# A change to a kernel

A Trainium2 kernel in raw Bass. Each change is traced through the code before it is run; then its result is given, and at the end why.

## The inputs

From the reference program:

~~~python
kernel_name = 'mk_prb_d1_jaxref_r4_bb15a5'
~~~

The reference program's inputs, by name, type and shape:

~~~text
L0_attn_x: float32 [2, 2048, 256]
L0_attn_w_down_q: float32 [128, 256]
L0_attn_w_down_kv: float32 [128, 256]
L0_attn_w_up_q: float32 [1024, 128]
L0_attn_w_up_k: float32 [1024, 128]
L0_attn_w_up_v: float32 [1024, 128]
L0_attn_w_out: float32 [256, 1024]
L0_attn_ln_scale: float32 [256]
L0_attn_ln_bias: float32 [256]
L0_ffn_router_w: float32 [256, 16]
L0_ffn_w_gate_up: float32 [16, 256, 512]
L0_ffn_w_down: float32 [16, 256, 256]
~~~

## The kernel

This version passes the check below. Parts that the changes do not touch are left out, as marked.

~~~python
from contextlib import ExitStack
import concourse.bass as bass
import numpy as np
from concourse import mybir
ALU = mybir.AluOpType
ACT = mybir.ActivationFunctionType
AX = mybir.AxisListType
F32 = mybir.dt.float32
F32R = mybir.dt.float32r
U32 = mybir.dt.uint32
P = 128
B, S, D = 2, 2048, 256
H, DH = 16, 64
E, F = 16, 256
LATENT = 128
TOKENS = B * S
TILES = TOKENS // P
CH = 512
CT = CH // P
KD = D // P
KT = S // P
QC = S // CH
EPS = 1e-5
SCALE = 1.0 / 8.0
PAIRS = B * H // 2
CHOICES = 2
SLOT_TILES = 80
assert SLOT_TILES >= CHOICES * TOKENS // P + E - 1
def need(eng, semaphore, value):
    if isinstance(value, int) and value <= 0:
        return
    eng.wait_ge(semaphore, value)
def within(n, total):
    return not isinstance(n, int) or 0 <= n < total
class Memory:
    def __init__(self, nc, ctx):
        self.nc, self.ctx = nc, ctx
    def sb(self, name, shape, dtype=F32):
        return self.ctx.enter_context(self.nc.sbuf_tensor(name, shape, dtype))
    def bank(self, name):
        return self.ctx.enter_context(self.nc.psum_tensor(name, [P, CH], F32))
    def sem(self, name):
        return self.ctx.enter_context(self.nc.semaphore(name))
def phase_norm(nc, x, wdq, wdkv, wuv, router, ln_scale, ln_bias, identity, iota, earlier, iota_tiles,
               v_scratch, xn_scratch, acc_scratch, slot_rows, cT, slots, weights, tile_expert):
    chunks = TOKENS // CH
    with ExitStack() as ctx:
# ... lines 48 to 73 left out
        ident = m.sb("ident", [P, P])
# ... lines 75 to 128 left out
        def rolled(eng, step):
            for n in range(4):
                step(n // 2, n % 2)
            with eng.Fori(2, chunks // 2) as i:
                for u in range(2):
                    step(i, u)
            step(chunks // 2, 0)
# ... lines 136 to 350 left out
        def _(pe):
            pe.wait_ge(weights_in, 16 * 10)
            def router_logits(n, v):
                need(pe, routed_out, n - 1)
                pe.wait_ge(evac_x, KD * n)
                for j in range(CT):
                    for k in range(KD):
                        mm = nc.tensor.matmul(c_bank[0][:, j * E:(j + 1) * E], xnT_c[v][:, k, j * P:(j + 1) * P],
# ... lines 359 to 366 left out
            def step(i, u):
# ... lines 368 to 374 left out
                if within(n - 1, chunks):
                    need(pe, routed_out, n if last else n - 1)
                    pe.wait_ge(evac_h, KD * n)
                    for c, w in enumerate((wdq_sb, wdkv_sb)):
                        for k in range(KD):
                            mm = nc.tensor.matmul(c_bank[c][:, :], w[:, k, :], hT_c[v][:, k, :], start=(k == 0), stop=(k == KD - 1))
                        mm.then_inc(latent, 1)
                if within(n, chunks):
                    for which, (src, done, evac) in enumerate(((xn[u], norm1, evac_x), (xn2[u], norm2, evac_h))):
                        pe.wait_ge(done, CT * (n + 1))
                        for k in range(KD):
                            need(pe, evac, KD * (n - 1) + k + 1)
                            for j in range(CT):
                                mm = nc.tensor.transpose(t_bank[2 * which + k][:, j * P:(j + 1) * P],
                                                         src[:, j, k * P:(k + 1) * P], ident[:, :])
                            mm.then_inc(turned, 1)
                if within(n - 1, chunks):
# ... lines 392 to 396 left out
                    for j in range(CT):
                        for half in range(2):
                            need(pe, v_out, VN * (n - 1) + 2 * (j - 1) + half + 1)
                            nc.tensor.matmul(v_bank[half][:, :], c_c[v][:, 1, j * P:(j + 1) * P],
                                             wuv_sb[:, half * CH:(half + 1) * CH], start=True, stop=True).then_inc(v_done, 1)
            rolled(pe, step)
def phase_experts(nc, w_gu, w_dn, w_qk, cos_t, sin_t, identity, xn_scratch, slot_rows, y_rows, qk_scratch,
                  cT, slots, tile_expert):
    PER = 16
# ... lines 406 to 408 left out
    with ExitStack() as ctx:
# ... lines 410 to 413 left out
        ident = m.sb("ident2", [P, P])
# ... lines 415 to 437 left out
        w_in = [m.sem(f"w_in{u}") for u in range(2)]
# ... lines 439 to 458 left out
        def rolled(eng, step):
            def turn(i, tiles):
                for j in range(PER):
                    step(PER * i + j, i, j, tiles)
            turn(0, False)
            with eng.Fori(1, FIRST // PER) as i:
                turn(i, False)
            turn(FIRST // PER, True)
            with eng.Fori(FIRST // PER + 1, STEPS // PER - 1) as i:
                turn(i, True)
            turn(STEPS // PER - 1, True)
            for j in range(3):
                step(STEPS + j, STEPS // PER, j, True)
# ... lines 472 to 474 left out
        def _(sp):
            def load_pair(pair, u):
                sp.dma_start(qk_sb[u][:, :, :], w_qk[pair % (H // 2)]).then_inc(w_in[u], 16)
# ... lines 478 to 483 left out
            sp.dma_start(ident[:, :], identity).then_inc(tables_in, 16)
            def step(s, i, j, tiles):
                u = j // 8 % 2
                f = s - FIRST
                if tiles and isinstance(f, int) and f == 0:
                    for n in range(STAGES):
                        sp.wait_ge(scattered[n], 16 * CHOICES * TILES // STAGES)
                    load_rows(0, i, j)
                    load_rows(1, i, j + 1)
                if within(s, STEPS):
                    if j % 8 == 2 and (not isinstance(i, int) or 2 * i + u + 1 < PAIRS):
                        need(sp, pr_done, 16 * (2 * i + u))
                        sp.sem_inc(passed2, 1)
                        load_pair(2 * i + u + 1, 1 - u)
                    at = slice(CH * (j % 4), CH * (j % 4 + 1))
                    sp.wait_ge(hi_done, s + 1)
                    sp.dma_start(qk_scratch[2 * i + u][:, 2 * (j % 8 // 4), at], hi[j % 2][:, :].bitcast(F32)).then_inc(stored[j % 2], 16)
                    sp.wait_ge(lo_done, s + 1)
                    sp.dma_start(qk_scratch[2 * i + u][:, 2 * (j % 8 // 4) + 1, at], lo[j % 2][:, :].bitcast(F32)).then_inc(stored[j % 2], 16)
                if tiles and within(f, SLOT_TILES) and within(f + 2, SLOT_TILES):
                    load_rows(f + 2, i, j)
                if tiles and within(f - 3, SLOT_TILES):
                    sp.wait_ge(y_set, f - 2)
                    sp.dma_start(y_rows.rearrange("(t p) d -> t p d", p=P)[f - 3], y[(j - 3) % 2][:, :]).then_inc(y_kept[(j - 3) % 2], 16)
# ... lines 508 to 512 left out
        def _(pe):
            def step(s, i, j, tiles):
# ... lines 515 to 520 left out
                if within(s, STEPS):
                    if j % 8 == 0:
                        pe.wait_ge(w_in[u], 16 * (i + 1))
# ... lines 524 to 531 left out
                if within(f, SLOT_TILES):
# ... lines 533 to 535 left out
                    for k in range(KD):
                        mm = nc.tensor.transpose(xt_bank[:, P * k:P * (k + 1)], rows[j % 2][:, P * k:P * (k + 1)], ident[:, :])
                    mm.then_inc(xt_done, 1)
                if within(f - 2, SLOT_TILES):
                    pe.wait_ge(gated_set, f - 1)
                    need(pe, gt_set, f - 2)
                    for k in range(F // P):
                        mm = nc.tensor.transpose(gt_bank[:, P * k:P * (k + 1)], gated[j % 2][:, P * k:P * (k + 1)], ident[:, :])
                    mm.then_inc(gt_done, 1)
                if within(f - 1, SLOT_TILES):
# ... lines 546 to 548 left out
                    for k in range(KD):
                        mm = nc.tensor.matmul(gu_bank[(j - 1) % 2][:, :], rowsT[(j - 1) % 2][:, k, :],
                                              gu_sb[:, bass.ds(gu_expert, 1), k, :].rearrange("p e f -> p (e f)"),
                                              start=(k == 0), stop=(k == KD - 1))
                    mm.then_inc(g_done, 1)
                if within(f - 3, SLOT_TILES):
                    pe.wait_ge(gt_set, f - 2)
                    need(pe, y_set, f - 3)
                    for k in range(F // P):
                        mm = nc.tensor.matmul(y_bank[:, 0:D], gatedT[(j - 3) % 2][:, k, :],
                                              dn_sb[:, bass.ds(dn_expert, 1), k, :].rearrange("p e d -> p (e d)"),
                                              start=(k == 0), stop=(k == F // P - 1))
                    mm.then_inc(y_done, 1)
            rolled(pe, step)
        @block.scalar
        def _(act):
            act.wait_ge(tables_in, 48)
            act.wait_ge(w_in[0], 16)
            def step(s, i, j, tiles):
                f = s - FIRST
                if not tiles and (not isinstance(i, int) or i > 0) and j % 2 == 0:
                    e = PER // 2 * (i - 1) + j // 2
                    act.dma_start(gu_sb[:, bass.ds(e, 1), :, :], w_gu[:, bass.ds(e, 1), :, :]).then_inc(experts_in, 16)
                    act.dma_start(dn_sb[:, bass.ds(e, 1), :, :], w_dn[:, bass.ds(e, 1), :, :]).then_inc(experts_in, 16)
                if within(s - 1, STEPS):
# ... lines 574 to 577 left out
                    nc.scalar.activation(hi[v][:, :], rot[v][:, :], ACT.Copy).then_inc(hi_done, 1)
                if tiles and within(f - 2, SLOT_TILES):
                    act.wait_ge(gt_done, f - 1)
                    need(act, y_done, f - 3)
                    nc.scalar.activation(gatedT[j % 2][:, :, :], gt_bank[:, 0:F].rearrange("p (k t) -> p k t", t=P), ACT.Copy).then_inc(gt_set, 1)
# ... lines 583 to 588 left out
        def _(dve):
            dve.wait_ge(tables_in, 48)
            def step(s, i, j, tiles):
                f = s - FIRST
                if within(s, STEPS):
                    need(dve, rot_done, s - 1)
                    at = slice(CH * (j % 4), CH * (j % 4 + 1))
                    for n, (out, table) in enumerate(((by_cos[j % 2], cos_sb), (by_sin[j % 2], sin_sb))):
                        dve.wait_ge(pr_done, 2 * s + n + 1)
                        nc.vector.tensor_tensor(out[:, :], pr_bank[n][:, :], table[:, at], ALU.mult).then_inc(mul_done, 1)
# ... lines 599 to 603 left out
                if tiles and within(f, SLOT_TILES):
                    dve.wait_ge(xt_done, f + 1)
                    need(dve, g_done, f - 1)
                    nc.vector.tensor_copy(rowsT[j % 2][:, :, :], xt_bank[:, 0:D].rearrange("p (k t) -> p k t", t=P)).then_inc(xt_set, 1)
                if within(s, STEPS):
# ... lines 609 to 611 left out
                    nc.vector.tensor_tensor(rot[j % 2][:, :], by_cos[j % 2][:, :], by_sin[j % 2][:, :], ALU.add).then_inc(rot_done, 1)
                if tiles and within(f - 1, SLOT_TILES):
                    dve.wait_ge(silu_done, f)
                    need(dve, gt_done, f - 2)
                    nc.vector.tensor_tensor(gated[(j - 1) % 2][:, :], silu[(j - 1) % 2][:, :], gu_bank[(j - 1) % 2][:, F:2 * F], ALU.mult
                                            ).then_inc(gated_set, 1)
                if tiles and within(f - 3, SLOT_TILES):
                    dve.wait_ge(y_done, f - 2)
                    need(dve, y_kept[(j - 3) % 2], 16 * uses(i, j - 3))
                    nc.vector.tensor_copy(y[(j - 3) % 2][:, :], y_bank[:, 0:D]).then_inc(y_set, 1)
            rolled(dve, step)
        @block.gpsimd
        def _(pool):
            def scatter(n):
                u = n % STAGES
                pool.wait_ge(staged[u], 16 * (n // STAGES + 1))
                for t in range(CT):
                    for choice in range(CHOICES):
                        at = CT * n + t
                        nc.gpsimd.indirect_dma_start(slot_rows, bass.IndirectOffsetOnAxis(ap=slots[:, choice, at:at + 1], axis=0),
                                                     stage[u][:, t, :], None).then_inc(scattered[u], 16)
            for n in range(TILES // CT):
                u = n % STAGES
                if n >= STAGES:
                    pool.wait_ge(scattered[u], 16 * CHOICES * CT * (n // STAGES))
                pool.dma_start(stage[u][:, :, :], xn_scratch[n].rearrange("(j p) d -> p j d", p=P)).then_inc(staged[u], 16)
                if n > 0:
# ... lines 639 to 691 stand in the diff
        rsum_set = m.sem("rsum_set")
        norm_done = m.sem("norm_done")
        op_done = m.sem("op_done")
        acc_done3 = m.sem("acc_done3")
        out_done = m.sem("out_done")
        acc_in = m.sem("acc_in")
        slot_set = m.sem("slot_set")
        fetched = [m.sem(f"fetched{n}") for n in range(CHOICES)]
# ... lines 700 to 767 stand in the diff
            out_t = out.rearrange("(t p) d -> p t d", p=P)
            for n in range(B * QC):
                last = GROUPS // B * (n // QC + 1) - QC + n % QC
                tiles = slice(CT * n, CT * (n + 1))
                sp.wait_ge(acc_done3, 2 * (last + 1))
                sp.wait_ge(mixed, CHOICES * CT * (n + 1))
                sp.dma_start(out_t[:, tiles, :], acc[:, tiles, :]).then_inc(out_done, 16)
# ... lines 775 to 975 stand in the diff
        return nc.dram_tensor(name, shape, F32).ap()
    v_scratch = scratch("v_scratch", (TOKENS // CH, P, H, CT, DH))
    qk_scratch = scratch("qk_scratch", (PAIRS, P, 4, S))
    xn_scratch = scratch("xn_scratch", (TOKENS // CH, CH, D))
    acc_scratch = scratch("acc_scratch", (P, TILES, D))
    slot_rows = scratch("slot_rows", (SLOT_TILES * P, D))
    y_rows = scratch("y_rows", (SLOT_TILES * P, D))
    with ExitStack() as ctx:
        slots = ctx.enter_context(nc.sbuf_tensor("slots", [P, CHOICES, TILES], U32))
        weights = ctx.enter_context(nc.sbuf_tensor("weights", [P, CHOICES, TILES], F32))
        with ExitStack() as inner:
            cT = inner.enter_context(nc.sbuf_tensor("cT", [P, 2, TOKENS], F32))
            tile_expert = inner.enter_context(nc.sbuf_tensor("tile_expert", [1, SLOT_TILES], mybir.dt.int32))
            phase_norm(nc, x, wdq, wdkv, wuv, router, ln_scale, ln_bias, identity, iota, earlier, iota_tiles,
                       v_scratch, xn_scratch, acc_scratch, slot_rows, cT, slots, weights, tile_expert)
            phase_experts(nc, w_gu, w_dn, w_qk, cos_t, sin_t, identity, xn_scratch, slot_rows, y_rows, qk_scratch,
                          cT, slots, tile_expert)
        phase_attention(nc, identity, row_mask, w_out, qk_scratch, v_scratch, acc_scratch, y_rows, slots, weights, out)
def rotary_tables():
    inv_freq = 1.0 / 10000.0 ** (np.arange(0, DH, 2, dtype=np.float32) / DH)
    freqs = np.outer(np.arange(S, dtype=np.float32), inv_freq)
    cos = np.concatenate([np.cos(freqs), np.cos(freqs)], -1)[:, ::2]
    sin = np.concatenate([np.sin(freqs), np.sin(freqs)], -1)[:, ::2]
    c, s = cos.T.astype(np.float32), sin.T.astype(np.float32)
# ... lines 1000 to 1039 left out
~~~

## The check

Each version is built for the chip and then run in the instruction-level simulator with its race detector on. The run must end, and the outputs must be finite and agree with the reference within bounds. A version can fail by a data race, a semaphore race, a deadlock, NaN or inf, wrong values, a read of memory that it has not written, or a refusal by the build. The simulator fills memory that was never written with NaN and refuses most reads of bytes that still belong to an earlier tile.

## Change 1, to the kernel above

~~~diff
--- before.py
+++ after.py
@@ -639,53 +639,65 @@
                     scatter(n - 1)
             scatter(TILES // CT - 1)
 def phase_attention(nc, identity, row_mask, w_out, qk_scratch, v_scratch, acc_scratch, y_rows, slots, weights, out):
-    CHUNKS = PAIRS * 8
-    GROUPS = CHUNKS // 2
-    PER = 16
-    ST = 16
-    KM = DH + CT
-    Q_LOAD, K_LOAD, V_LOAD = 6 * 16, 4 * 16, 10 * 16
+    GROUPS = PAIRS * QC
+    BATCH = 2
+    BATCHES = KT // BATCH
+    PER = 2 * QC * BATCHES
+    TOTAL = GROUPS * BATCHES
+    LEAD = BATCHES + 1
+    RING = 8
+    HALF = KT // 2
+    PAIRS_B = PAIRS // B
     ADDS = (6, 7)
     AFTER = ({0: 1, 1: 1, 3: 2, 4: 3, 5: 4, 6: 5, 7: 6}, {0: 1, 1: 2, 3: 3, 4: 4, 5: 5, 6: 6, 7: 7})
+    K_LOAD, V_LOAD = 16, 16 * QC
     with ExitStack() as ctx:
         m = Memory(nc, ctx)
-        q_hh = [m.sb(f"q_hh{u}", [P, S], F32R) for u in range(2)]
-        q_lm = [m.sb(f"q_lm{u}", [KM, S], F32R) for u in range(2)]
-        k_hl = [[m.sb(f"k_hl{w}{u}", [P, S], F32R) for u in range(2)] for w in range(2)]
-        k_h1 = [[m.sb(f"k_h1{w}{u}", [KM, S], F32R) for u in range(2)] for w in range(2)]
-        v_sb = [[m.sb(f"v_sb{w}{u}", [P, KT, DH]) for u in range(2)] for w in range(2)]
+        q_hl = m.sb("q_hl", [P, 2, S], F32R)
+        k_hl = [m.sb(f"k_hl{w}", [P, 2, S], F32R) for w in range(2)]
+        v_sb = [m.sb(f"v_sb{w}", [P, 2, KT, DH]) for w in range(2)]
         acc = m.sb("acc", [P, TILES, D])
         slot_now = [m.sb(f"slot_now{n}", [P, 1], U32) for n in range(CHOICES)]
         y_in = [m.sb(f"y_in{n}", [P, D]) for n in range(CHOICES)]
-        w_out_sb = m.sb("w_out_sb", [P, H // 2, D])
-        probs = m.sb("probs", [P, 8, CH])
+        w_pair = [m.sb(f"w_pair{w}", [P, D]) for w in range(2)]
+        probs = m.sb("probs", [P, 2 * RING, CH])
         pair_sum = m.sb("pair_sum", [P, 2, CH])
         sums = [m.sb(f"sums{n}", [P, 2, CH]) for n in range(2)]
+        o_raw = [m.sb(f"o_raw{n}", [P, CH]) for n in range(2)]
+        l_turned = m.sb("l_turned", [P, CH // 32, 32])
+        l_inv = m.sb("l_inv", [P, CH // 32])
         rsum = m.sb("rsum", [P, CH])
         normed = [m.sb(f"normed{n}", [P, CH]) for n in range(2)]
-        maxes = [m.sb(f"maxes{n}", [P, CT, 4]) for n in range(2)]
-        neg_max = [m.sb(f"neg_max{n}", [P, KM]) for n in range(2)]
+        maxes = [m.sb(f"maxes{n}", [P, 2, CT, 4]) for n in range(2)]
+        neg_max = m.sb("neg_max", [P, 2, DH])
+        row_max = [m.sb(f"row_max{n}", [P, CH], F32R) for n in range(2)]
         ident = m.sb("ident3", [P, P])
-        mask_sb = m.sb("mask_sb", [KM, CT, P])
-        ones_sb = m.sb("ones_sb", [P, DH])
-        s_bank = [m.bank(f"s_bank{n}") for n in range(2)]
-        a_bank = [m.bank(f"a_bank{n}") for n in range(2)]
-        o_bank = [m.bank(f"o_bank{n}") for n in range(2)]
-        m_bank = [m.bank(f"m_bank{n}") for n in range(2)]
+        mask_sb = m.sb("mask_sb", [P, CT, P])
+        ones_row = m.sb("ones_row", [P, P], F32R)
+        ones_sum = m.sb("ones_sum", [P, DH])
+        def wide(name, banks):
+            return ctx.enter_context(nc.psum_tensor(name, [P, banks, CH], F32))
+        s_bank = [wide(f"s_bank{n}", 2) for n in range(BATCH)]
+        a_bank = wide("a_bank", 2)
+        o_bank = m.bank("o_bank")
+        m_bank = m.bank("m_bank")
         consts_in = m.sem("consts_in")
         consts_set = m.sem("consts_set")
         blank_set = m.sem("blank_set")
+        mask_clear = m.sem("mask_clear")
         q_in = [m.sem(f"q_in{n}") for n in range(QC)]
         k_in = [m.sem(f"k_in{w}") for w in range(2)]
         v_in = [m.sem(f"v_in{w}") for w in range(2)]
+        w_in = [m.sem(f"w_in3_{w}") for w in range(2)]
         s_done = m.sem("s_done")
         exp_done = m.sem("exp_done")
         a_done = m.sem("a_done")
-        max_done = [m.sem(f"max_done{n}") for n in range(2)]
+        max_done = m.sem("max_done")
         negmax_set = m.sem("negmax_set")
         row_done = m.sem("row_done")
         row_set = m.sem("row_set")
         pv_done = m.sem("pv_done")
+        o_out = m.sem("o_out")
         pair_done = m.sem("pair_done")
         add_done = m.sem("add_done")
         l_done = m.sem("l_done")
@@ -700,68 +712,69 @@
         passed3, passed4 = m.sem("passed3"), m.sem("passed4")
         mixed = m.sem("mixed")
         block = ctx.enter_context(nc.Block())
-        def rolled(eng, chunk):
+        def rolled(eng, batch):
             def turn(i, cs):
                 for c in cs:
-                    chunk(PER * i + c, i, c)
-            turn(-1, (PER - 3, PER - 2, PER - 1))
+                    batch(PER * i + c, i, c)
+            turn(-1, range(PER - LEAD, PER))
             turn(0, range(PER))
-            with eng.Fori(1, CHUNKS // PER - 1) as i:
+            with eng.Fori(1, TOTAL // PER - 1) as i:
                 turn(i, range(PER))
-            turn(CHUNKS // PER - 1, range(PER))
-            turn(CHUNKS // PER, (0, 1))
-        def group(i, c):
-            return PER // 2 * i + c // 2
+            turn(TOTAL // PER - 1, range(PER))
+            turn(TOTAL // PER, range(BATCHES))
         def ahead(i, c, n):
             return i + (c + n) // PER, (c + n) % PER
+        def group(i, c):
+            return 2 * QC * i + c // BATCHES
         def adds(i, c, n):
-            return PER // 2 * sum(ADDS) * i + sum(ADDS) * (c // 2) + ADDS[0] * (c % 2) + AFTER[c % 2][n]
+            half = c * BATCH // HALF
+            return sum(ADDS) * (2 * QC * i + half // 2) + ADDS[0] * (half % 2) + AFTER[half % 2][n]
         @block.sync
         def _(sp):
             def load_q(pair, n):
                 at = slice(CH * n, CH * (n + 1))
-                for u in range(2):
-                    src = qk_scratch[pair][DH * u:DH * (u + 1), :, at]
-                    for dst, kind in ((q_hh[u][0:DH, at], 0), (q_hh[u][DH:P, at], 0), (q_lm[u][0:DH, at], 1)):
-                        sp.dma_start(dst.bitcast(F32), src[:, kind, :]).then_inc(q_in[n], 16)
+                sp.dma_start(q_hl[:, :, at].bitcast(F32), qk_scratch[pair][:, 0:2, at]).then_inc(q_in[n], 16)
             def load_k(pair, w):
-                for u in range(2):
-                    src = qk_scratch[pair][DH * u:DH * (u + 1), :, :]
-                    for half in range(2):
-                        sp.dma_start(k_hl[w][u][DH * half:DH * (half + 1), :].bitcast(F32), src[:, 2 + half, :]).then_inc(k_in[w], 16)
+                sp.dma_start(k_hl[w][:, :, :].bitcast(F32), qk_scratch[pair][:, 2:4, :]).then_inc(k_in[w], 16)
             def load_v(pair, w):
-                b, pair_of_b = pair // (H // 2), pair % (H // 2)
-                for u in range(2):
-                    sp.dma_start(k_h1[w][u][0:DH, :].bitcast(F32), qk_scratch[pair][DH * u:DH * (u + 1), 2, :]).then_inc(v_in[w], 16)
-                    for c in range(QC):
-                        sp.dma_start(v_sb[w][u][:, CT * c:CT * (c + 1), :],
-                                     v_scratch[QC * b + c][:, bass.ds(2 * pair_of_b + u, 1), :, :].rearrange("p h j d -> p (h j) d")
-                                     ).then_inc(v_in[w], 16)
+                b, pair_of_b = pair // PAIRS_B, pair % PAIRS_B
+                for c in range(QC):
+                    sp.dma_start(v_sb[w][:, :, CT * c:CT * (c + 1), :].rearrange("p h j d -> p h (j d)"),
+                                 v_scratch[QC * b + c][:, bass.ds(2 * pair_of_b, 2), :, :].rearrange("p h j d -> p h (j d)")
+                                 ).then_inc(v_in[w], 16)
+            def load_w(pair, w):
+                sp.dma_start(w_pair[w][:, :], w_out.rearrange("(h p) n -> h p n", p=P)[pair % PAIRS_B]).then_inc(w_in[w], 16)
             load_q(0, 0)
             load_k(0, 0)
-            load_q(0, 1)
             sp.dma_start(ident[:, :], identity).then_inc(consts_in, 16)
-            sp.dma_start(mask_sb[DH:KM, :, :], row_mask.rearrange("m (t q) -> m t q", q=P)).then_inc(consts_in, 16)
+            sp.wait_ge(mask_clear, 1)
+            sp.sem_inc(passed4, 1)
+            for u in range(2):
+                sp.dma_start(mask_sb[DH * u:DH * u + CT, :, :], row_mask.rearrange("m (t q) -> m t q", q=P)).then_inc(consts_in, 16)
+            for n in (1, 2, 3):
+                load_q(0, n)
             load_v(0, 0)
-            sp.dma_start(w_out_sb[:, :, :], w_out.rearrange("(h p) n -> p h n", p=P)).then_inc(consts_in, 16)
+            load_w(0, 0)
             sp.dma_start(acc[:, :, :], acc_scratch).then_inc(acc_in, 16)
-            for n in (2, 3):
-                load_q(0, n)
             load_k(1, 1)
             load_v(1, 1)
+            load_w(1, 1)
             def turn(i, last):
                 for w in range(2):
                     if last and w == 1:
                         return
                     for n in range(QC):
-                        sp.wait_ge(s_done, 16 * (PER * i + 8 * w + 2 * n + 2))
+                        sp.wait_ge(s_done, KT * (2 * QC * i + QC * w + n + 1))
                         sp.sem_inc(passed4, 1)
                         load_q(2 * i + w + 1, n)
                     if not last:
-                        sp.wait_ge(pv_done, 8 * (PER * i + 8 * w + 8))
+                        sp.wait_ge(pv_done, KT * (2 * QC * i + QC * w + QC))
                         sp.sem_inc(passed4, 1)
                         load_k(2 * i + w + 2, w)
                         load_v(2 * i + w + 2, w)
+                        sp.wait_ge(op_done, 2 * (2 * QC * i + QC * w + QC))
+                        sp.sem_inc(passed4, 1)
+                        load_w(2 * i + w + 2, w)
             with sp.Fori(0, PAIRS // 2 - 1) as i:
                 turn(i, False)
             turn(PAIRS // 2 - 1, True)
@@ -775,201 +788,240 @@
             sp.wait_ge(out_done, 16 * B * QC)
         @block.tensor
         def _(pe):
-            def scores_T(k, i, c, n):
-                w, u, q = c // 8, n % 2, CH * (c // 2 % QC)
-                tile = 8 * (c % 2) + n // 2
+            def maxima(i, c, j):
+                i, c = ahead(i, c, LEAD)
+                g8, s = c // BATCHES, BATCH * (c % BATCHES) + j
+                w, slot = g8 // QC, g8 % QC
+                q, keys = CH * slot + P * (s // 4), CH * (s % 4)
+                if s == 0 and slot == 0:
+                    pe.wait_ge(k_in[w], K_LOAD * (i + 1))
+                if s == 0:
+                    pe.wait_ge(q_in[slot], 16 * (2 * i + w + 1))
+                need(pe, max_done, BATCH * (PER * i + c) + j)
+                for u in range(2):
+                    head = slice(DH * u, DH * (u + 1))
+                    mm = nc.tensor.matmul(a_bank[:, u, :], q_hl[head, 0, q:q + P], k_hl[w][head, 0, keys:keys + CH],
+                                          start=True, stop=True)
+                mm.then_inc(a_done, 1)
+            def scores(t, i, c, j):
+                g8, tile = c // BATCHES, BATCH * (c % BATCHES) + j
+                w, q = g8 // QC, CH * (g8 % QC)
                 keys = slice(P * tile, P * (tile + 1))
-                if n == 0 and c % 8 == 0:
-                    pe.wait_ge(v_in[w], V_LOAD * (i + 1))
-                if n == 0 and c % 2 == 0:
-                    pe.wait_ge(row_set, k + 2)
-                need(pe, exp_done, 16 * k + n - 1)
-                nc.tensor.matmul(s_bank[n % 2][:, :], k_hl[w][u][:, keys], q_hh[u][:, q:q + CH], start=True, stop=False)
-                nc.tensor.matmul(s_bank[n % 2][:, :], k_h1[w][u][:, keys], q_lm[u][:, q:q + CH], start=False, stop=True
-                                 ).then_inc(s_done, 1)
-            def scores(k, i, c, n):
-                i, c = ahead(i, c, 3)
-                w, u, slot = c // 8, c % 2, c // 2 % QC
-                q = CH * slot + P * (n // 4)
-                if n == 0 and c % 8 == 0:
-                    pe.wait_ge(k_in[w], K_LOAD * (i + 1))
-                if n == 0 and c % 2 == 0:
-                    pe.wait_ge(q_in[slot], Q_LOAD * (2 * i + w + 1))
-                need(pe, max_done[n % 2], 8 * (k + 3) + n // 2)
-                nc.tensor.matmul(a_bank[n % 2][:, :], q_hh[u][:, q:q + P], k_hl[w][u][:, CH * (n % 4):CH * (n % 4 + 1)],
-                                 start=True, stop=True).then_inc(a_done, 1)
-            def values(k, i, c, pair):
-                if pair == 0 and c % 2 == 0:
-                    need(pe, norm_done, group(i, c) - 1)
-                pe.wait_ge(exp_done, 16 * k + 2 * pair + 2)
+                need(pe, exp_done, BATCH * t + j - 1)
+                for k_part, q_part in ((0, 0), (1, 0), (0, 1)):
+                    for u in range(2):
+                        head = slice(DH * u, DH * (u + 1))
+                        nc.tensor.matmul(s_bank[j][:, u, :], k_hl[w][head, k_part, keys], q_hl[head, q_part, q:q + CH],
+                                         start=(k_part == 0 and q_part == 0), stop=False)
+                if tile == 0:
+                    pe.wait_ge(row_set, group(i, c) + 1)
                 for u in range(2):
-                    mm = nc.tensor.matmul(o_bank[c // 2 % 2][DH * u:DH * (u + 1), :], v_sb[c // 8][u][:, 8 * (c % 2) + pair, :],
-                                          probs[:, (2 * pair + u) % 8, :], start=(c % 2 == 0 and pair == 0),
-                                          stop=(c % 2 == 1 and pair == 7))
+                    head = slice(DH * u, DH * (u + 1))
+                    mm = nc.tensor.matmul(s_bank[j][:, u, :], ones_row[head, :], row_max[g8 % 2][head, :], start=False, stop=True)
+                mm.then_inc(s_done, 1)
+            def values(t, i, c, j):
+                g8, tile = c // BATCHES, BATCH * (c % BATCHES) + j
+                w, n = g8 // QC, BATCH * t + j
+                if tile == 0:
+                    need(pe, o_out, group(i, c))
+                    if g8 % QC == 0:
+                        pe.wait_ge(v_in[w], V_LOAD * (i + 1))
+                pe.wait_ge(exp_done, n + 1)
+                for u in range(2):
+                    mm = nc.tensor.matmul(o_bank[DH * u:DH * (u + 1), :], v_sb[w][:, u, tile, :],
+                                          probs[:, 2 * ((BATCH * c + j) % RING) + u, :], start=(tile == 0), stop=(tile == KT - 1))
                 mm.then_inc(pv_done, 1)
-            def output(k, i, c, half):
-                i, c = ahead(i, c, -3)
-                pair = (2 * i + c // 8) % (H // 2)
-                pe.wait_ge(norm_done, group(i, c) + 1)
-                need(pe, row_set, min(k + 3, CHUNKS) if isinstance(k, int) else k + 3)
+            def denominators(g, g8):
+                pe.wait_ge(add_done, sum(ADDS) * g)
+                need(pe, acc_done3, 2 * (g - 1))
+                for u in range(2):
+                    mm = nc.tensor.matmul(m_bank[DH * u:DH * (u + 1), :], ones_sum[:, :], sums[(g8 - 1) % 2][:, u, :],
+                                          start=True, stop=True)
+                mm.then_inc(l_done, 1)
+            def output(g, i, g8, half):
+                i1, w = (i, (g8 - 1) // QC) if g8 > 0 else (i - 1, 1)
+                if half == 0:
+                    if (g8 - 1) % QC == 0:
+                        pe.wait_ge(w_in[w], 16 * (i1 + 1))
+                    pe.wait_ge(norm_done, g)
+                else:
+                    pe.wait_ge(acc_done3, 2 * g - 1)
                 for t in range(2):
-                    tile = slice(P * (2 * half + t), P * (2 * half + t + 1))
-                    mm = nc.tensor.matmul(m_bank[half][:, D * t:D * (t + 1)], normed[c // 2 % 2][:, tile],
-                                          w_out_sb[:, bass.ds(pair, 1), :].rearrange("p h n -> p (h n)"), start=True, stop=True)
+                    for u in range(2):
+                        q = P * (2 * half + t) + DH * u
+                        mm = nc.tensor.matmul(m_bank[DH * u:DH * (u + 1), D * t:D * (t + 1)], normed[(g8 - 1) % 2][:, q:q + DH],
+                                              w_pair[w][:, :], start=True, stop=True)
                 mm.then_inc(op_done, 1)
-            def chunk(k, i, c):
-                g = group(i, c)
-                for pair in range(8):
-                    for n in (2 * pair, 2 * pair + 1):
-                        if within(k, CHUNKS):
-                            scores_T(k, i, c, n)
-                        if within(k + 3, CHUNKS):
-                            scores(k, i, c, n)
-                    if pair < 2 and within(k - 1, CHUNKS):
-                        values(k - 1, *ahead(i, c, -1), pair + 6)
-                    if pair >= 2 and within(k, CHUNKS):
-                        values(k, i, c, pair - 2)
-                    if pair in (3, 4) and c % 2 == 1 and within(g - 1, GROUPS):
-                        output(k, i, c, pair - 3)
-                    if pair == 3 and c % 2 == 0 and within(g - 1, GROUPS):
-                        pe.wait_ge(add_done, sum(ADDS) * g)
-                        need(pe, acc_done3, 2 * (g - 1))
-                        for u in range(2):
-                            mm = nc.tensor.matmul(m_bank[1][DH * u:DH * (u + 1), :], ones_sb[:, :], sums[(c // 2 - 1) % 2][:, u, :],
-                                                  start=True, stop=True)
-                        mm.then_inc(l_done, 1)
-                    if pair == 0 and within(k + 2, CHUNKS):
-                        if isinstance(k, int) and k == -2:
-                            pe.wait_ge(consts_in, 48)
-                            pe.wait_ge(consts_set, 6)
-                            pe.wait_ge(blank_set, 3)
-                        pe.wait_ge(negmax_set, k + 3)
-                        need(pe, row_set, k + 2)
-                        need(pe, acc_done3, 2 * (g - 2) + 1)
-                        nc.tensor.transpose(m_bank[0][0:KM, 0:P], neg_max[c % 2][:, :], ident[:, :]).then_inc(row_done, 1)
-            rolled(pe, chunk)
+            def maxima_rows(g):
+                if isinstance(g, int) and g == -1:
+                    pe.wait_ge(consts_in, 48)
+                    pe.wait_ge(consts_set, 1)
+                    pe.wait_ge(blank_set, 2)
+                pe.wait_ge(negmax_set, g + 2)
+                need(pe, acc_done3, 2 * g)
+                for u in range(2):
+                    mm = nc.tensor.matmul(m_bank[DH * u:DH * (u + 1), 0:P], neg_max[:, u, :], ident[:, :], start=True, stop=True)
+                mm.then_inc(row_done, 1)
+            def batch(t, i, c):
+                g, g8, b = group(i, c), c // BATCHES, c % BATCHES
+                if within(t + LEAD, TOTAL):
+                    maxima(i, c, 0)
+                if within(t, TOTAL):
+                    scores(t, i, c, 0)
+                    scores(t, i, c, 1)
+                if within(t + LEAD, TOTAL):
+                    maxima(i, c, 1)
+                if b == 2 and within(g - 1, GROUPS):
+                    denominators(g, g8)
+                if b in (4, 6) and within(g - 1, GROUPS):
+                    output(g, i, g8, (4, 6).index(b))
+                if b == 7 and within(g + 1, GROUPS):
+                    maxima_rows(g)
+                if within(t, TOTAL):
+                    values(t, i, c, 0)
+                    values(t, i, c, 1)
+            rolled(pe, batch)
         @block.scalar
         def _(act):
-            def chunk(k, i, c):
-                for n in range(ST):
-                    if within(k, CHUNKS):
-                        if n % 2 == 0:
-                            need(act, pv_done, 8 * k + n // 2 - 3)
-                        if n % 2 == 0 and (n >= 8 or not isinstance(k, int) or k > 0):
-                            before, pair = (k, n // 2 - 4) if n >= 8 else (k - 1, n // 2 + 4)
-                            if pair in (2, 3):
-                                act.wait_ge(pair_done, before + 1)
-                            else:
-                                act.wait_ge(add_done, adds(*(ahead(i, c, 0) if n >= 8 else ahead(i, c, -1)), pair))
-                        act.wait_ge(s_done, 16 * k + n + 1)
-                        nc.scalar.activation(probs[:, n % 8, :], s_bank[n % 2][:, :], ACT.Exp, scale=SCALE).then_inc(exp_done, 1)
-            rolled(act, chunk)
+            def batch(t, i, c):
+                g, g8, b = group(i, c), c // BATCHES, c % BATCHES
+                if b == 0 and within(g - 1, GROUPS):
+                    act.wait_ge(pv_done, KT * g)
+                    need(act, norm_done, g - 2)
+                    nc.scalar.activation(o_raw[(g8 - 1) % 2][:, :], o_bank[:, :], ACT.Copy).then_inc(o_out, 1)
+                if not within(t, TOTAL):
+                    return
+                for j in range(BATCH):
+                    n, pair = BATCH * t + j, (BATCH * c + j) % RING
+                    i1, c1 = ahead(i, c, -RING // BATCH)
+                    if within(t - RING // BATCH, TOTAL):
+                        act.wait_ge(pv_done, n - RING + 1)
+                        if pair in (2, 3):
+                            act.wait_ge(pair_done, 2 * 2 * QC * i1 + c1 * BATCH // HALF + 1)
+                        else:
+                            act.wait_ge(add_done, adds(i1, c1, pair))
+                    act.wait_ge(s_done, n + 1)
+                    nc.scalar.activation(probs[:, 2 * pair:2 * pair + 2, :], s_bank[j][:, :, :], ACT.Exp, scale=SCALE
+                                         ).then_inc(exp_done, 1)
+            rolled(act, batch)
         @block.vector
         def _(dve):
-            for n in range(2):
-                nc.vector.memset(neg_max[n][:, :], 0.0).then_inc(blank_set, 1)
-            nc.vector.memset(ones_sb[:, :], 1.0).then_inc(blank_set, 1)
-            dve.wait_ge(blank_set, 3)
-            def add_output(k, i, c, half):
-                g = group(i, c) - 1
+            nc.vector.memset(neg_max[:, :, :], 0.0).then_inc(blank_set, 1)
+            nc.vector.memset(ones_sum[:, :], 1.0).then_inc(blank_set, 1)
+            dve.wait_ge(blank_set, 2)
+            def maxima(i, c, j):
+                i, c = ahead(i, c, LEAD)
+                g8, s = c // BATCHES, BATCH * (c % BATCHES) + j
+                k = BATCH * (PER * i + c) + j
+                dve.wait_ge(a_done, k + 1)
+                nc.vector.tensor_reduce(maxes[g8 % 2][:, :, s // 4, s % 4:s % 4 + 1], a_bank[:, :, :], AX.X, ALU.max
+                                        ).then_inc(max_done, 1)
+                if s == KT - 1:
+                    g = group(i, c)
+                    dve.wait_ge(max_done, KT * (g + 1))
+                    need(dve, row_done, g)
+                    nc.vector.tensor_reduce(neg_max[:, :, 0:CT], maxes[g8 % 2][:, :, :, :], AX.X, ALU.max, negate=True
+                                            ).then_inc(negmax_set, 1)
+            def mix_experts(g, i, g8):
+                choice, tile = g8 % 2, 4 * i + g8 // 2
                 if isinstance(g, int) and g == 0:
                     dve.wait_ge(acc_in, 16)
-                i1, c1 = ahead(i, c, -3)
-                tile = TILES // B * (i1 // (PAIRS // B // 2)) + CT * (c1 // 2 % QC) + 2 * half
+                dve.wait_ge(fetched[choice], 16 * (tile + 1))
+                need(dve, acc_done3, 2 * g)
+                need(dve, mixed, g)
+                at = acc[:, bass.ds(tile, 1), :].rearrange("p t d -> p (t d)")
+                nc.vector.scalar_tensor_tensor(at, y_in[choice][:, :], weights[:, choice, bass.ds(tile, 1)], at, ALU.mult, ALU.add
+                                               ).then_inc(mixed, 1)
+            def sum_pairs(i, c):
+                half = c * BATCH // HALF
+                n = 2 * 2 * QC * i + half
+                dve.wait_ge(exp_done, HALF * n + 4)
+                if not isinstance(n, int) or n > 0:
+                    i1, c1 = ahead(i, c, -HALF // BATCH)
+                    dve.wait_ge(add_done, adds(i1, c1, 3))
+                nc.vector.tensor_tensor(pair_sum[:, :, :], probs[:, 4:6, :], probs[:, 6:8, :], ALU.add).then_inc(pair_done, 1)
+            def invert(g):
+                dve.wait_ge(l_done, g)
+                need(dve, rsum_set, 3 * (g - 1))
+                nc.vector.transpose(l_turned[:, :, :].rearrange("p b j -> p (b j)"), m_bank[:, :]).then_inc(rsum_set, 1)
+                dve.wait_ge(rsum_set, 3 * g - 2)
+                nc.vector.reciprocal(l_inv[:, :], l_turned[:, :, 0]).then_inc(rsum_set, 1)
+                dve.wait_ge(rsum_set, 3 * g - 1)
+                need(dve, norm_done, g - 1)
+                nc.vector.transpose(rsum[:, :].rearrange("p (b j) -> p b j", j=32),
+                                    l_inv[:, :].unsqueeze(2).broadcast_to([P, CH // 32, 32])).then_inc(rsum_set, 1)
+            def normalise(g, g8):
+                v = (g8 - 1) % 2
+                dve.wait_ge(rsum_set, 3 * g)
+                dve.wait_ge(o_out, g)
+                need(dve, op_done, 2 * (g - 2))
+                nc.vector.tensor_tensor(normed[v][:, :], o_raw[v][:, :], rsum[:, :], ALU.mult).then_inc(norm_done, 1)
+            def add_output(g, i, g8, half):
+                i1, h8 = (i, g8 - 1) if g8 > 0 else (i - 1, 2 * QC - 1)
+                tile = TILES // B * (i1 // (PAIRS_B // 2)) + CT * (h8 % QC) + 2 * half
                 at = acc[:, bass.ds(tile, 2), :]
-                dve.wait_ge(op_done, 2 * g + half + 1)
-                need(dve, acc_done3, 2 * g + half - 7)
-                need(dve, mixed, g + 1)
-                nc.vector.tensor_tensor(at, m_bank[half][:, :].rearrange("p (t n) -> p t n", n=D), at, ALU.add
-                                        ).then_inc(acc_done3, 1)
-            def chunk(k, i, c):
-                g = group(i, c)
-                for n in range(16):
-                    if within(k + 3, CHUNKS):
-                        dve.wait_ge(a_done, 16 * (k + 3) + n + 1)
-                        nc.vector.tensor_reduce(maxes[(c + 1) % 2][:, n // 4, n % 4:n % 4 + 1], a_bank[n % 2][:, :], AX.X, ALU.max
-                                                ).then_inc(max_done[n % 2], 1)
-                    if n == 9 and within(k, CHUNKS):
-                        dve.wait_ge(exp_done, 16 * k + 8)
-                        if not isinstance(k, int) or k > 0:
-                            dve.wait_ge(add_done, adds(*ahead(i, c, -1), 3))
-                        nc.vector.tensor_tensor(pair_sum[:, :, :], probs[:, 4:6, :], probs[:, 6:8, :], ALU.add).then_inc(pair_done, 1)
-                    if n == (3, 5)[c % 2] and within(k + 2, CHUNKS):
-                        if isinstance(k, int) and k == -2:
-                            dve.wait_ge(consts_in, 48)
-                            dve.wait_ge(consts_set, 6)
-                        q = CH * (ahead(i, c, 2)[1] // 2 % QC)
-                        dve.wait_ge(row_done, k + 3)
-                        nc.vector.tensor_tensor(q_lm[c % 2][DH:KM, q:q + CH].rearrange("m (t q) -> m t q", q=P),
-                                                m_bank[0][DH:KM, 0:P].unsqueeze(1).broadcast_to([CT, CT, P]),
-                                                mask_sb[DH:KM, :, :], ALU.mult).then_inc(row_set, 1)
-                    if n in (11, 13) and c % 2 == 1 and within(g - 1, GROUPS):
-                        add_output(k, i, c, (11, 13).index(n))
-                    if n == (11, 1)[c % 2] or n in (13, 15) and c % 2 == 0:
-                        part = 3 if c % 2 else (11, 13, 15).index(n)
-                        if within(g - 1, GROUPS):
-                            dve.wait_ge(l_done, g)
-                            need(dve, norm_done, g - 1)
-                            at = slice(P * part, P * (part + 1))
-                            nc.vector.reciprocal(rsum[:, at], m_bank[1][:, at]).then_inc(rsum_set, 1)
-                    if n == 3 and c % 2 == 1 and within(g - 1, GROUPS):
-                        dve.wait_ge(rsum_set, 4 * g)
-                        dve.wait_ge(pv_done, 16 * g)
-                        need(dve, op_done, 2 * (g - 2))
-                        v = (c // 2 - 1) % 2
-                        nc.vector.tensor_tensor(normed[v][:, :], o_bank[v][:, :], rsum[:, :], ALU.mult).then_inc(norm_done, 1)
-                    if n == 15 and c % 2 == 1 and within(k, CHUNKS):
-                        choice, tile = c // 2 % 2, 4 * i + c // 4
-                        if isinstance(k, int) and k == 1:
-                            dve.wait_ge(acc_in, 16)
-                        dve.wait_ge(fetched[choice], 16 * (tile + 1))
-                        need(dve, acc_done3, 2 * g)
-                        need(dve, mixed, g)
-                        at = acc[:, bass.ds(tile, 1), :].rearrange("p t d -> p (t d)")
-                        nc.vector.scalar_tensor_tensor(at, y_in[choice][:, :], weights[:, choice, bass.ds(tile, 1)], at, ALU.mult, ALU.add
-                                                       ).then_inc(mixed, 1)
-                if within(k + 3, CHUNKS):
-                    for n in range(2):
-                        dve.wait_ge(max_done[n], 8 * (k + 4))
-                    need(dve, row_done, k + 2)
-                    nc.vector.tensor_reduce(neg_max[(c + 1) % 2][:, DH:KM], maxes[(c + 1) % 2][:, :, :], AX.X, ALU.max, negate=True
-                                            ).then_inc(negmax_set, 1)
-            rolled(dve, chunk)
+                dve.wait_ge(op_done, 2 * g - 1 + half)
+                need(dve, acc_done3, 2 * (g - 1) + half - 7)
+                dve.wait_ge(mixed, g)
+                nc.vector.tensor_tensor(at, m_bank[:, :].rearrange("p (t n) -> p t n", n=D), at, ALU.add).then_inc(acc_done3, 1)
+            def spread_rows(g, g8):
+                if isinstance(g, int) and g == -1:
+                    dve.wait_ge(consts_in, 48)
+                dve.wait_ge(row_done, g + 2)
+                nc.vector.tensor_tensor(row_max[(g8 + 1) % 2][:, :].rearrange("p (t q) -> p t q", q=P),
+                                        m_bank[:, 0:P].unsqueeze(1).broadcast_to([P, CT, P]), mask_sb[:, :, :], ALU.mult
+                                        ).then_inc(row_set, 1)
+            def batch(t, i, c):
+                g, g8, b = group(i, c), c // BATCHES, c % BATCHES
+                if within(t + LEAD, TOTAL):
+                    maxima(i, c, 0)
+                    maxima(i, c, 1)
+                if b in (1, 5) and within(g, GROUPS):
+                    sum_pairs(i, c)
+                if b == 2 and within(g - 1, GROUPS):
+                    invert(g)
+                if b == 3 and within(g - 1, GROUPS):
+                    normalise(g, g8)
+                if b in (4, 6) and within(g - 1, GROUPS):
+                    add_output(g, i, g8, (4, 6).index(b))
+                if b == 7 and within(g + 1, GROUPS):
+                    spread_rows(g, g8)
+                if b == 7 and within(g, GROUPS):
+                    mix_experts(g, i, g8)
+            rolled(dve, batch)
         @block.gpsimd
         def _(pool):
-            def chunk(k, i, c):
-                if not within(k, CHUNKS):
+            def batch(t, i, c):
+                if c * BATCH % HALF or not within(t, TOTAL):
                     return
-                g = group(i, c)
-                if c % 2 == 0:
+                g, g8, half = group(i, c), c // BATCHES, c * BATCH // HALF % 2
+                n = 2 * 2 * QC * i + c * BATCH // HALF
+                if half == 0:
+                    choice, tile = g8 % 2, 4 * i + g8 // 2
+                    need(pool, mixed, g - 1)
+                    need(pool, fetched[choice], 16 * tile)
+                    nc.gpsimd.tensor_copy(slot_now[choice][:, :], slots[:, choice, bass.ds(tile, 1)]).then_inc(slot_set, 1)
+                    pool.wait_ge(slot_set, g + 1)
+                    pool.sem_inc(passed3, 1)
+                    nc.gpsimd.indirect_dma_start(y_in[choice][:, :], None, y_rows, bass.IndirectOffsetOnAxis(ap=slot_now[choice][:, :], axis=0)
+                                                 ).then_inc(fetched[choice], 16)
+                if half == 0:
                     need(pool, l_done, g - 1)
-                total = sums[c // 2 % 2]
-                for pair in ((1, 3, 4, 5, 6, 7) if c % 2 == 0 else (0, 1, 3, 4, 5, 6, 7)):
+                total = sums[g8 % 2]
+                for pair in ((1, 3, 4, 5, 6, 7) if half == 0 else (0, 1, 3, 4, 5, 6, 7)):
                     if pair == 3:
-                        pool.wait_ge(pair_done, k + 1)
+                        pool.wait_ge(pair_done, n + 1)
                         term = pair_sum[:, :, :]
                     else:
-                        pool.wait_ge(exp_done, 16 * k + 2 * pair + 2)
-                        term = probs[:, 2 * (pair % 4):2 * (pair % 4) + 2, :]
-                    first = c % 2 == 0 and pair == 1
+                        pool.wait_ge(exp_done, HALF * n + pair + 1)
+                        term = probs[:, 2 * pair:2 * pair + 2, :]
+                    first = half == 0 and pair == 1
                     need(pool, add_done, adds(i, c, pair) - 1)
                     nc.gpsimd.tensor_tensor(total[:, :, :], probs[:, 0:2, :] if first else total[:, :, :], term, ALU.add
                                             ).then_inc(add_done, 1)
-                if c % 2 == 0:
-                    n, tile = c // 2 % 2, 4 * i + c // 4
-                    need(pool, mixed, g - 1)
-                    need(pool, fetched[n], 16 * tile)
-                    nc.gpsimd.tensor_copy(slot_now[n][:, :], slots[:, n, bass.ds(tile, 1)]).then_inc(slot_set, 1)
-                    pool.wait_ge(slot_set, g + 1)
-                    pool.sem_inc(passed3, 1)
-                    nc.gpsimd.indirect_dma_start(y_in[n][:, :], None, y_rows, bass.IndirectOffsetOnAxis(ap=slot_now[n][:, :], axis=0)
-                                                 ).then_inc(fetched[n], 16)
-            for n in range(2):
-                nc.gpsimd.memset(q_lm[n][DH:KM, :].bitcast(F32), 0.0).then_inc(consts_set, 1)
-                for w in range(2):
-                    nc.gpsimd.memset(k_h1[w][n][DH:KM, :].bitcast(F32), 1.0).then_inc(consts_set, 1)
-            pool.wait_ge(consts_set, 6)
-            rolled(pool, chunk)
+            nc.gpsimd.memset(mask_sb[:, :, :], 0.0).then_inc(mask_clear, 1)
+            nc.gpsimd.memset(ones_row[:, :].bitcast(F32), 1.0).then_inc(consts_set, 1)
+            rolled(pool, batch)
 def program(nc, x, wdq, wdkv, w_qk, wuv, w_out, ln_scale, ln_bias, router, w_gu, w_dn,
             identity, iota, earlier, iota_tiles, row_mask, cos_t, sin_t, out):
     def scratch(name, shape):
~~~

### Trace

1. Diff in order.
 - Constants: GROUPS=64, BATCHES=8, PER=64, TOTAL=512, LEAD=9, RING=8, HALF=8.
 - Buffers: q_hl, k_hl and v_sb are merged per head pair, and w_pair holds one pair each in place of w_out_sb; probs holds 16 slots; o_raw, l_turned, l_inv, row_max and ones_row are new, and ones_sum replaces ones_sb.
 - PSUM: s_bank 2x2 banks, a_bank 2, o_bank 1, m_bank 1.
 - Semaphores: mask_clear, w_in and o_out are added; max_done becomes one.
 - `rolled` steps by batch.
 - SP: merged loads, a mask wait and per-pair w loads.
 - PE: maxima, scores, values, denominators, output and maxima_rows.
 - ACT: an o_bank copy and a two-bank exp. DVE: the inversion by transposes. Pool: the gather comes first, adds go by half.

2. Space. PSUM is 4+2+1+1 = 8 banks, exactly full. SBUF per partition is about 16K (q) + 32K (k) + 16K (v) + 32K (acc) + 32K (probs) + roughly 36K of smaller tiles, about 165K, far below the limit.

3. Loop trips. `turn(-1, range(PER - LEAD, PER))` gives t=-9..-1; turn 0 gives 0..63; Fori gives i=1..6; turn 7 gives 448..511; the tail gives 512..519. At t=-9 maxima covers batch 0. At t=-1, c=63, so b=7 and g=-1, and maxima_rows(-1) runs. At t=-9, b=7 but g+1=-1, so it does not.

4. Loads. q_in[slot] receives one DMA per pair and the wait is `16 * (2 * i + w + 1)`. k_in[w] receives 16 per load, matched by K_LOAD; V_LOAD=64 matches four DMAs. Can load_q overwrite q that is still read? It waits `s_done` 16(8i+4w+n+1), which is 16 for pair 0 slot 0; maxima of that slot precede those scores on PE, and matmuls complete in program order, as the TensorE page says. k and v wait pv_done through the pair's last group. w_pair waits op_done 2(8i+4w+4), the pair's eight output instructions.

5. Can SP's longer chain deadlock? Its op_done wait for pair p clears in group (p+1,0) at b=6. The next need is q for (p+2,0), used by maxima at group (p+1,2), b=7; SP issues that load after s_done of (p+1,0). k for p+2 was issued before the op_done wait. The last turn loads q for pair 15 and returns. No cycle there.

6. Maxima. PE waits max_done >= k before tile k writes a_bank, so the single pair of banks is free. Heads u use row tiles 0-63 and 64-127; the PSUM page forbids two row tiles in one bank at once, but u also selects the bank. DVE reduces into `maxes[..., s // 4, s % 4]`, query tile and key chunk as in the matmul. At s=15 it waits max_done 16(g+1) and row_done g, so neg_max is free. Group 0 finishes at t=-2, before maxima_rows(-1) wants negmax_set 1.

7. Row term. neg_max.T @ ident puts -max of query tile t in row 64u+t, zeros elsewhere from the memset. mask_sb is cleared by Pool; SP waits mask_clear, then writes rows 64u..64u+3; DVE waits consts_in 48 (ident plus two masks). row_max then has one nonzero row per tile and head, and ones_row sums it. ones_row is covered by consts_set, and neg_max and ones_sum by blank_set 2, on PE. Group 0 scores wait row_set 1; spread(-1) wrote row_max[(7+1)%2]=0, the one read. Overwriting row_max[(g+1)%2] follows row_done g+2, after PE finished group g-1.

8. Scores. s_bank[j] waits exp_done 2t+j-1, meaning the exp of tile n-2. start is true once per bank, for (0,0), and three later products accumulate. Head u stays in bank u. The three hi/lo terms are the ones used before.

9. Ring. Tile n uses slot n%8, and 2*64 is a multiple of 8. ACT waits pv_done n-7, hence tile n-8. For t=4, c=4: i1=0, c1=0, pair 0 wants adds(0,0,0)=1, the first add, which reads slots 0 and 1. Pairs 2 and 3 want pair_done 1. DVE's sum at b=1 waits exp_done 8n+4, slots 2 and 3 included. At b=5, n=1: add_done adds(0,1,3)=2, so pair_sum is consumed. A group totals 6+7=13 adds, as `sum(ADDS) * g` expects. Pool's reuse of sums waits l_done g-1, the denominators of group g-2.

10. o_bank. ACT at b=0 waits pv_done 16g, copies, and increments o_out; values at tile 0 wait o_out >= g. At t=8g PE issues scores before values and ACT copies first, so neither waits on the other's later work. o_raw reuse waits norm_done g-2. At t=512 the copy runs before the `return`.

11. m_bank has four users per group and a bank collision would be an error. The previous spread is covered by row_set g+1 at scores tile 0. Denominators also wait acc_done3 2(g-1). DVE transposes it out; output half 0 waits norm_done g, which follows rsum_set 3g. Half 1 waits acc_done3 2g-1; maxima_rows waits 2g. At g=64 no spread is pending that group 63 had not waited for. Each holder leaves before the next write.

12. Inversion. Block transpose gives l_turned[32Q+r,b,j]=m_bank[32Q+j,32b+r]; all 64 rows of a head agree, so column j=0 holds l[32b+r]. After reciprocal and the broadcast transpose, rsum[32Q+j,32b+r] is 1/l[32b+r], which is right. Each RAW has a rsum_set wait (3g-2, 3g-1, 3g), as the Trainium skill's VectorE page asks for same-engine reads. m_bank is fully written, so no NaN enters. Is a three-dimensional, step-0 input to transpose accepted? The Trainium skill describes 32x32 blocks in SBUF and does not say; both operands have shape [P,16,32], so the printed shapes agree. This is residual doubt.

13. Output and acc. q=P(2half+t)+64u lands on partitions 64u, query row 64u of the tile. Two start matmuls in one bank clear only bits and neither accumulates. The w_in wait falls at g8=1 and 5 with i1=i, the first output of each pair. add_output uses h8=g8-1, or 7 with i-1. It waits mixed g; mix waits acc_done3 2g and acc_in at g=0. The final stores want acc_done3 58 for n=0 and mixed 8, and later 64; GROUPS=64 supplies 128 and 64.

14. Gather. Choice g8%2, tile 4i+g8//2; slot_now and y_in are reused only after mixed g-1, and slot_set g+1 precedes the DMA. DVE's mix waits fetched 16(tile+1).

15. Cross-engine order within a slot: denominators (b2), invert (b2), normalise (b3), output (b4), add (b4), output and add (b6), rows and spread (b7). DVE's maxima each batch need PE's maxima of that batch, which PE issues ahead of those stages, and at s=15 also row_done g, which PE's rows at b7 of the group before have raised. No waiting cycle forms.

16. Weighing. No fault is found. The riskiest new access is the reuse of the single m_bank, closed by `need(pe, acc_done3, 2 * g)` together with `pe.wait_ge(row_set, group(i, c) + 1)` and the other waits of step 11. What remains open is builder acceptance of the broadcast transpose. The forecast is that the version passes.

Verdict before the run: it passes the check (chance of passing: 79 in 100).

### Result

The version passed the check. It also gave the right result on a Trainium2 chip.

## Why change 1 passed

A near version failed with a semaphore race:

~~~text
SemaphoreRace: DVE (I-19227) waits for semaphore $162 consts_set >= 2, which can be met by Pool (I-21828) (incremented it to 1), DVE (I-19224) (incremented it to 2) and also by DVE (I-19224) (incremented it to 2), DVE (I-19225) (incremented it to 4): on hardware the wait may pass after either.
~~~

From that version to this one (the hunks that bear on the fault; 6 others are left out):

~~~diff
--- before.py
+++ after.py
@@ -684,4 +684,5 @@
         consts_in = m.sem("consts_in")
         consts_set = m.sem("consts_set")
+        blank_set = m.sem("blank_set")
         mask_clear = m.sem("mask_clear")
         q_in = [m.sem(f"q_in{n}") for n in range(QC)]
@@ -854,5 +856,6 @@
                 if isinstance(g, int) and g == -1:
                     pe.wait_ge(consts_in, 48)
-                    pe.wait_ge(consts_set, 4)
+                    pe.wait_ge(consts_set, 1)
+                    pe.wait_ge(blank_set, 2)
                 pe.wait_ge(negmax_set, g + 2)
                 need(pe, acc_done3, 2 * g)
@@ -904,7 +907,7 @@
         @block.vector
         def _(dve):
-            nc.vector.memset(neg_max[:, :, :], 0.0).then_inc(consts_set, 1)
-            nc.vector.memset(ones_sum[:, :], 1.0).then_inc(consts_set, 1)
-            dve.wait_ge(consts_set, 2)
+            nc.vector.memset(neg_max[:, :, :], 0.0).then_inc(blank_set, 1)
+            nc.vector.memset(ones_sum[:, :], 1.0).then_inc(blank_set, 1)
+            dve.wait_ge(blank_set, 2)
             def maxima(i, c, j):
                 i, c = ahead(i, c, LEAD)
@@ -1008,17 +1020,6 @@
                     nc.gpsimd.tensor_tensor(total[:, :, :], probs[:, 0:2, :] if first else total[:, :, :], term, ALU.add
                                             ).then_inc(add_done, 1)
-                if half == 0:
-                    choice, tile = g8 % 2, 4 * i + g8 // 2
-                    need(pool, mixed, g - 1)
-                    need(pool, fetched[choice], 16 * tile)
-                    nc.gpsimd.tensor_copy(slot_now[choice][:, :], slots[:, choice, bass.ds(tile, 1)]).then_inc(slot_set, 1)
-                    pool.wait_ge(slot_set, g + 1)
-                    pool.sem_inc(passed3, 1)
-                    nc.gpsimd.indirect_dma_start(y_in[choice][:, :], None, y_rows, bass.IndirectOffsetOnAxis(ap=slot_now[choice][:, :], axis=0)
-                                                 ).then_inc(fetched[choice], 16)
             nc.gpsimd.memset(mask_sb[:, :, :], 0.0).then_inc(mask_clear, 1)
             nc.gpsimd.memset(ones_row[:, :].bitcast(F32), 1.0).then_inc(consts_set, 1)
-            nc.gpsimd.memset(sums[0][:, :, :], 0.0).then_inc(consts_set, 1)
-            pool.wait_ge(consts_set, 4)
             rolled(pool, batch)
 def program(nc, x, wdq, wdkv, w_qk, wuv, w_out, ln_scale, ln_bias, router, w_gu, w_dn,
~~~

The easiest place to break was the start-up handshake. In the near version two DVE memsets and two Pool memsets all incremented `consts_set`, and DVE then ran `dve.wait_ge(consts_set, 2)`. The message says that wait can be met with Pool's I-21828 among the increments, or by DVE's own I-19224 and I-19225: a count of 2 did not say which memsets had finished. Likely I-19224 and I-19225 are the `neg_max` and `ones_sum` memsets.

Here `blank_set` is incremented only by those two DVE memsets, so `dve.wait_ge(blank_set, 2)` names both. `consts_set` keeps one producer, Pool's `ones_row` memset. PE waits for each separately: `pe.wait_ge(consts_set, 1)` and `pe.wait_ge(blank_set, 2)`. The `mask_sb` memset has its own `mask_clear`. The rule comes from the message: a wait must not be reachable through different sets of unordered increments.

The same edit also moves Pool's gather, which the near version issued after its half-0 adds. Here the gather comes first, and DVE's mix runs at b == 7, after the b == 1 step that raises the `pair_done` those adds need. Where the near version ran its mix is not printed.

The trace in hindsight. The forecast was right. Step 7 reached the deciding lines, "ones_row is covered by consts_set, and neg_max and ones_sum by blank_set 2", but did not say that each semaphore has increments from one engine only, which is what closes the race. Step 13 is false in "Two start matmuls in one bank": `output` issues four there, two values of t by two of u, two of them on each 64-partition half; none accumulates, so its conclusion stands. Step 4's "eight output instructions" are likewise eight `output` calls of four matmuls each, and `op_done` counts the calls, so its wait is right. Step 15 lists the `m_bank` stages and leaves out the mix; step 14 gives its gather waits without testing Pool's order against DVE's. The result settles step 12's doubt: the build took the broadcast transpose, and the values were right in the simulator and on the chip.

To carry over. When a change adds start-up memsets on several engines, list every increment of each semaphore waited on and check that the wait's count can be reached by one set of increments only.
